# A change to a kernel

A Trainium2 kernel in raw Bass. Each change is traced through the code before it is run; then its result is given, and at the end why.

## The inputs

From the reference program:

~~~python
kernel_name = 'mk_flamingo_gated_d4_seqx_r8_6b1b33'
~~~

The reference program's inputs, by name, type and shape:

~~~text
x: float32 [4, 256, 256]
ctx_2048: float32 [4, 512, 256]
mask_BxS2_ik0: int32 [4, 512]
mask_BxS2_bk0: bool [4, 512]
g_xattn: float32 [4]
g_ffn: float32 [4]
L0_xattn_Wq: float32 [256, 256]
L0_xattn_bq: float32 [256]
L0_xattn_Wk: float32 [256, 256]
L0_xattn_bk: float32 [256]
L0_xattn_Wv: float32 [256, 256]
L0_xattn_bv: float32 [256]
L0_xattn_Wo: float32 [256, 256]
L0_xattn_bo: float32 [256]
L0_xattn_ln_gamma: float32 [256]
L0_xattn_ln_beta: float32 [256]
L0_xattn_residual_scale: float32 []
L0_ffn_gate_w: float32 [8, 256]
L0_ffn_w_gate: float32 [8, 256, 176]
L0_ffn_w_up: float32 [8, 256, 176]
L0_ffn_w_down: float32 [8, 176, 256]
L0_ffn_shgate_w: float32 [256]
L0_ffn_shw_gate: float32 [256, 352]
L0_ffn_shw_up: float32 [256, 352]
L0_ffn_shw_down: float32 [352, 256]
L1_ffn_router_w: float32 [256, 8]
L1_ffn_shared_gate: float32 [256, 256]
L1_ffn_shared_up: float32 [256, 256]
L1_ffn_shared_down: float32 [256, 256]
L1_ffn_w_gate: float32 [8, 256, 128]
L1_ffn_w_up: float32 [8, 256, 128]
L1_ffn_w_down: float32 [8, 128, 256]
L2_xattn_wq: float32 [256, 256]
L2_xattn_bq: float32 [256]
L2_xattn_wkv: float32 [512, 256]
L2_xattn_bkv: float32 [512]
L2_xattn_wp: float32 [256, 256]
L2_xattn_bp: float32 [256]
L2_ffn_up_weight: float32 [1024, 256]
L2_ffn_down_weight: float32 [256, 1024]
L2_ffn_up_scale: float32 [1024]
L2_ffn_down_scale: float32 [256]
L2_ffn_output_scale: float32 [1]
L3_xattn_context_lens: int32 [1]
L3_xattn_Wq: float32 [256, 256]
L3_xattn_bq: float32 [256]
L3_xattn_gq: float32 [256]
L3_xattn_Wk: float32 [256, 256]
L3_xattn_bk: float32 [256]
L3_xattn_gk: float32 [256]
L3_xattn_Wv: float32 [256, 256]
L3_xattn_bv: float32 [256]
L3_xattn_Wk_img: float32 [256, 256]
L3_xattn_bk_img: float32 [256]
L3_xattn_gk_img: float32 [256]
L3_xattn_Wv_img: float32 [256, 256]
L3_xattn_bv_img: float32 [256]
L3_xattn_Wo: float32 [256, 256]
L3_xattn_bo: float32 [256]
L3_ffn_gate_w: float32 [16, 256]
L3_ffn_w1: float32 [16, 352, 256]
L3_ffn_w2: float32 [16, 256, 176]
L3_ffn_shared_w1: float32 [704, 256]
L3_ffn_shared_w2: float32 [256, 352]
~~~

## The kernel

This version passes the check below. Parts that the changes do not touch are left out, as marked.

~~~python
from contextlib import ExitStack
import numpy as np
import concourse.bass as bass
from concourse import mybir
F32 = mybir.dt.float32
F32R = mybir.dt.float32r
I32 = mybir.dt.int32
U8 = mybir.dt.uint8
ACT = mybir.ActivationFunctionType
ALU = mybir.AluOpType
AX = mybir.AxisListType
P = 128
D = 256
KC = D // P
B = 4
S = 256
M = 512
T = B * S // P
QT = S // P
KT = M // P
NH = 16
HD = D // NH
NP = NH // 2
G = NH // 4
VW = HD + 1
IMG = 257
HALF = 512
SCALE = 1.0 / HD ** 0.5
EXP50P = float(np.exp(np.float64(50.0)))
EXP50N = float(np.exp(np.float64(-50.0)))
FAR = -float(2.0 ** 100)
# ... lines 32 to 48 left out
NB = 5
# ... lines 50 to 95 left out
HALVES = 2
JJ = NP // HALVES
HALF_UNITS = UNITS_OF_BATCH // HALVES
AUG = 3 * HD
# ... lines 100 to 189 left out
        for part in range(PARTS):
# ... lines 191 to 256 left out
        self.blk, self.steps = blk, order(blk)
# ... lines 258 to 262 left out
        for kind, names in raised.items():
# ... lines 264 to 275 left out
        self.bank, self.before, self.left = {}, {}, {}
# ... lines 277 to 279 left out
        for st in first:
# ... lines 281 to 291 left out
        for st in self.steps + self.late:
# ... lines 293 to 306 left out
        for st in [st for some in self.lead.values() for st in some] + self.steps + self.late:
# ... lines 308 to 312 left out
def flamingo(nc, a, out):
# ... lines 314 to 319 left out
    def sb(name, shape, dt=F32):
        offset = top[0]
        top[0] += -(-size(shape, dt) // 32) * 32
        assert first + top[0] <= nc.sbuf_usable_end, name
        return at(name, offset, shape, dt)
# ... lines 325 to 328 left out
    x = sb("x", [P, T, D])
    ctx_hi = sb("ctx_hi", [P, KC, B * M], F32R)
    ctx_lo = sb("ctx_lo", [P, KC, B * M], F32R)
    KREG = region(32768)
    kst = [at(f"keys{i}", KREG + i * 16384, [P, NP, M], F32R) for i in range(2)]
    cn_raw = at("cn_raw", KREG, [P, 2, KT, D])
    mask_u8 = at("mask_u8", KREG + 16384, [P, B, M], U8)
    mask_row = at("mask_row", KREG + 12288, [P, 2, M], F32R)
    QREG = region(32768)
    qst = [at(f"queries{i}", QREG + i * 16384, [P, 2, NP, S], F32R) for i in range(2)]
    cn_hi = at("cn_hi", QREG, [P, 2, KT, D], F32R)
    cn_lo = at("cn_lo", QREG + 8192, [P, 2, KT, D], F32R)
    VS = NH * VW + 16
    values = sb("values", [P, 2, 5, VS])
# ... lines 343 to 348 left out
    pn = at("pn", KREG + 24576, [P, 2, M])
    pt_lo = at("pt_lo", KREG + 8192, [P, 2, KT, P], F32R)
    bias_raw = at("bias_raw", PREG + 16384, [P, NB, D])
    w_hi = sb("w_hi", [P, 6, KC, D], F32R)
# ... lines 353 to 358 left out
    kt_st = at("keys_turned", SREG, [P, 2, 2, M], F32R)
# ... lines 360 to 368 left out
    gate_raw = sb("gate_raw", [P, KC, 16])
    gate_hi = sb("gate_hi", [P, KC, 16], F32R)
    OREG = region(8192)
    o_t = at("o_t", OREG, [P, G, 2 * S])
    pt_hi = at("pt_hi", OREG, [P, 2, KT, P], F32R)
# ... lines 374 to 387 left out
    ct_raw = [at(f"ct_raw{b}", (PREG, OREG)[b // 2] + b % 2 * 4096, [P, KC, M]) for b in range(B)]
    kn = sb("kn", [P, 2, D])
    bias = sb("bias", [P, NB, D], F32R)
    rows = sb("rows", [P, 4, D])
    xn = sb("xn", [P, QT, D])
    xt_hi = sb("xt_hi", [P, KC, S], F32R)
    xt_lo = sb("xt_lo", [P, KC, S], F32R)
    o_n = sb("o_n", [P, QT, D])
    ot_hi, ot_lo = xt_hi, xt_lo
    o_tmp = sb("o_tmp", [P, D])
    consts = sb("consts", [P, 8])
    is_img, not_img = (consts[:, 4 * i:4 * i + 4] for i in range(2))
    half_rows = sb("half_rows", [P, 2, P], F32R)
    ident_r = sb("ident_r", [P, P], F32R)
    ident = ident_r[:, :].bitcast(F32)
    ident_raw = at("ident_raw", PREG + 22528, [P, P])
    w2_diag = at("w2_diag", KREG + 18432, [P, 4, P])
    nmx = sb("nmx", [P, HALVES, 2, 16])
# ... lines 406 to 411 stand in the diff
    mv = sb("mv", [P, T, 2])
    ve = sb("ve", [P, T])
    rstd = sb("rstd", [P, T])
# ... lines 415 to 423 stand in the diff
    res_scale = scal[:, 0:1]
    psum_cm = nc.psum_tensor("psum", [P, 8, 512], F32)
    ctx = ExitStack()
    psum = ctx.enter_context(psum_cm)
    sems = {}
    def sem(name):
        if name not in sems:
            sems[name] = ctx.enter_context(nc.semaphore(name))
        return sems[name]
    kd = nc.dram_tensor("keys_out", (B, 2, 2, HD, NP, M), F32, kind="Internal").ap()
    qd = nc.dram_tensor("queries_out", (B, 2, 3, HD, NP, S), F32, kind="Internal").ap()
    nd = nc.dram_tensor("maxima_out", (B, HALVES, 64, P), F32, kind="Internal").ap()
# ... lines 436 to 441 stand in the diff
        if kind in plans[blk].total:
            return plans[blk].total[kind]
        return {"xn_done": B, "st_full": UNITS_OF_BATCH * B, "p_exp": UNITS_OF_BATCH * B,
                "p_done": 0 if peak else PARTS * B, "neg_done": HALVES * B if peak else 0, "o_full": PARTS * B,
                "o_done": G * B, "on_done": B if peak else 0, "pw": {0: 2 * B, 2: B, 3: 4 * B}[blk]}[kind]
    counted = {}
    def before_attention(kind, blk):
        if (kind, blk) not in counted:
            counted[kind, blk] = sum(attention_events(kind, g) for g in (0, 2, 3) if g < blk)
        return counted[kind, blk]
    ATTENTION_EVENTS = (
        "xn_done a_full b_full hi_done lo_done ss_done kn_done v_done nm_done dt_done wo_done "
        "st_full p_exp p_done mx_full mx_done o_full o_done neg_done on_done pw_in pw_out").split()
    FF_EVENTS = (
        "f_xn f_xt f_hi f_lo f_rt f_cb f_ct f_cth f_pin f_pout f_gf f_sd f_sw f_uf f_hm f_hh "
        "f_hr f_dd f_w1h f_w1r f_w2h f_w2r f_acc f_gh f_gl f_re f_ree").split()
    MEMORY_EVENTS = ("c_xn c_xt c_hi c_lo c_cnh c_cnl c_sf c_mx c_pn c_tf c_th c_tl c_pv c_x c_pin c_pout "
                     "c_mr q_int q_t q_tc q_diag q_sp q_sc").split()
# ... lines 460 to 468 stand in the diff
    chain = {"dve": 0, "pool": 0}
    def wait(eng, kind, n):
        if isinstance(n, int) and n <= 0:
            return
        eng.wait_ge(sems[kind], n)
    def link(eng, name, ins):
        chain[name] += 1
        ins.then_inc(sems[name], 1)
        eng.wait_ge(sems[name], chain[name])
    def then(ins, kind):
        ins.then_inc(sems[kind], 1)
    def passes(eng, dst, lhs, rhs, start=True, stop=True, groups=KC):
        pairs = [(i, j) for i in range(len(lhs)) for j in range(len(rhs)) if i + j < 2]
        n = 0
        for k in range(groups):
            for i, j in pairs:
                last = eng.matmul(dst, lhs[i](k), rhs[j](k), start=start and n == 0,
                                  stop=stop and n == groups * len(pairs) - 1, skip_group_check=True)
                n += 1
        return last
    zeroed = [0]
    def zero_stack(eng, stack):
        then(eng.memset(stack[:, :].bitcast(F32), 0.0), "q_zeroed")
# ... lines 492 to 500 stand in the diff
        nparts = 2 if two else 1
        plan = plans[blk]
        steps = plan.steps
        score_banks = SCORE_BANKS[blk]
        layer = (0, 2, 3).index(blk)
# ... lines 506 to 546 left out
        def buf(b):
            return (FIRST_BUFFER[blk] + b) % 2
# ... lines 549 to 551 left out
        def add_bias(eng, dst, mat, m=P, stop=True):
            i = BIAS[(blk, mat)]
            return eng.matmul(dst, half_rows[:, i // NB, 0:m], bias[:, i % NB, :], start=False,
# ... lines 555 to 557 left out
        def ctx_cols(b, lo_, hi_):
            return [lambda c: ctx_hi[:, c, b * M + lo_:b * M + hi_],
                    lambda c: ctx_lo[:, c, b * M + lo_:b * M + hi_]]
        def key_bias(m):
            return bias_c[:, (0 if blk == 0 else 4) + m:(0 if blk == 0 else 4) + m + 1]
        def wait_loaded(eng, b, ph):
            eng.wait_ge(sems[f"d_r{buf(b)}{ph}"], landed(blk, b))
            if b < 2:
                wait(eng, f"d_au{buf(b)}", constants(blk, buf(b)))
                eng.wait_ge(sems["q_zeroed"], {0: 2, 2: 3 + b, 3: 4 + min(b, 1)}[blk])
                eng.wait_ge(sems["s_zeroed"], 1)
        def pe(eng):
            def project(mats, dst, mm_lhs):
                for mat, m in mats:
                    last = passes(eng, dst[0:m], mm_lhs(m), parts(mat), stop=(blk, mat) not in BIAS)
                    if (blk, mat) in BIAS:
                        last = add_bias(eng, dst[0:m], mat, m)
                return last
            def wait_weights(mat):
# ... lines 577 to 585 left out
                else:
                    eng.wait_ge(sems["w3_l"], {WK: 2, WV: 4, WQ: 5, WO: 6}[mat])
                    eng.wait_ge(sems["bias_l"], 2)
            def keys_turned(st):
# ... lines 590 to 595 left out
                then(passes(eng, bank(st), parts(WK, slice(m * P, (m + 1) * P)), ctx_cols(b, 0, M)), "b_full")
            def token_pair(st, mat, img):
# ... lines 598 to 601 left out
                for k in range(2):
                    kt = 2 * i + k
# ... lines 604 to 678 left out
            def scores(c, u):
# ... lines 680 to 690 left out
                pair, kt = 2 * (part // 2) + k // 2, 2 * (part % 2) + k % 2
                dst = psum[:, score_banks[n % len(score_banks)], :].rearrange("p (h c) -> p h c", c=S)
# ... lines 693 to 770 left out
        def act(eng, between={}):
            def copy_hi(st, fill, dst, src=None):
                filled(eng, fill)
                then(eng.activation(dst, bank(fill) if src is None else src, ACT.Copy), "hi_done")
            def keys_hi(st):
                _, b, i = st
                if b and i == 0:
                    eng.wait_ge(sems["d_kw"], written(b - 1))
                if blk and b == 0 and i == 0:
                    ff_wait(eng, blk - 1, *(("f_xt", 2 * KC) if two else ("f_ct", 2)))
                if blk != 3:
                    fill = ("kt", b, i)
                    filled(eng, fill)
                    then(eng.activation(kt_st[:, i, 1, :], bank(fill), ACT.Identity, bias=key_bias(i)), "hi_done")
# ... lines 785 to 788 left out
            def queries_hi(st):
                b = st[1]
                if b:
                    eng.wait_ge(sems["d_qw"], written(b - 1))
# ... lines 793 to 799 left out
                for m in range(2):
                    ins = eng.activation(qt_st[:, m, 0, :], bank(fill)[:, m * S:(m + 1) * S], ACT.Identity,
                                         bias=bias_c[:, 2 + m:3 + m])
                then(ins, "hi_done")
            def turned_hi(st, fill, dst):
                wait_readers(eng, st, ("q", "wo"))
                copy_hi(st, fill, dst[:, :, :].rearrange("p c t -> p (c t)"))
# ... lines 807 to 815 left out
            def values_of(st):
# ... lines 817 to 821 left out
                def put(slot, kts, scale=1.0):
                    src = bank(fill)[:, kts[0] * D:(kts[-1] + 1) * D].rearrange("p (s h c) -> p s h c", c=HD, h=NH)
                    dst = values[:, b % 2, slot:slot + len(kts), 0:NH * VW].rearrange(
                        "p s (h c) -> p s h c", c=VW)[:, :, :, 0:HD]
                    return eng.activation(dst, src, ACT.Copy, scale=scale)
                if two and i == 1:
# ... lines 828 to 832 left out
            def maxima_turned(st):
                _, b, ph = st
                n = HALVES * (B * (layer - 1) + b) + ph
                if n:
                    eng.wait_ge(sems["d_nw"], 16 * n)
                filled(eng, ("nt", b, ph))
                rows_ = 32 * nparts
                then(eng.activation(nm_st[0:rows_, :], bank(("nt", b, ph))[0:rows_, 0:P], ACT.Copy), "nm_done")
            def exponentials(c, u):
# ... lines 842 to 862 stand in the diff
                    eng.wait_ge(sems["ct_l"], B - 1)
                if g == 0 and c:
                    filled(eng, ("dt", c - 1, QT - 1, nparts - 1))
                wd = nparts * S
                then(eng.activation(o_t[:, g, 0:wd], psum[:, SUM_BANK, 0:wd], ACT.Copy), "o_done")
# ... lines 868 to 895 left out
            def begin():
                if two:
                    for v_buf in range(2):
                        eng.activation(values[:, v_buf, 2, 0:NH * VW].rearrange("p (h c) -> p h c", c=VW)[:, :, HD],
                                       is_img[:, 2:3].to_broadcast([P, NH]), ACT.Copy)
            return Run(do, begin)
        def pool_root(eng, n, src, dst, width, times=None):
            w(eng, "pw_in", n + 1)
            ins = eng.tensor_tensor(dst, src, half_neg[:, 0:width], ALU.pow)
            if times is not None:
                link(eng, "pool", ins)
                ins = eng.tensor_tensor(dst, dst, times, ALU.mult)
            then(ins, "pw_out")
        def pool(eng, between={}):
            def move(dst, src, name):
                eng.dma_start(dst, src).then_inc(sems[name], 16)
            def wait_buffer(b, ph):
                if b > 1:
                    w(eng, "st_full", UNITS_OF_BATCH * (b - 2) + HALF_UNITS * (ph + 1))
            def constant_rows(b):
                for m in range(2):
                    r, n = 64 * m + AUG, HD - 1 if two else HD
                    src = a["aug_k"][layer, 0:n].rearrange("r (one c) -> r one c", one=1)
                    move(kst[buf(b)][r:r + n, :, :], src.to_broadcast([n, NP, M]), f"d_au{buf(b)}")
# ... lines 920 to 925 stand in the diff
                pairs = slice(JJ * ph, JJ * (ph + 1))
                for m in range(2):
# ... lines 928 to 933 stand in the diff
                if blk and b == 0:
                    eng.wait_ge(sems["d_aq"], 16 * B)
                pairs = slice(JJ * ph, JJ * (ph + 1))
                slots = 3 if peak else 2
                for m in range(2):
                    src, r = qd[b, m, 0:slots, :, pairs, :].rearrange("s r j c -> (s r) j c"), 64 * m
                    move(qst[buf(b)][r:r + HD, m, pairs, :], src[0:HD], f"d_r{buf(b)}{ph}")
                    move(qst[buf(b)][r + HD:r + HD * (slots + 1), m, pairs, :], src, f"d_r{buf(b)}{ph}")
            def maxima_in(b, ph):
                eng.wait_ge(sems["d_nw"], 16 * (HALVES * (B * (layer - 1) + b) + ph + 1))
                pairs = slice(JJ * ph, JJ * (ph + 1))
                n = 2 * nparts
                turned = nd[b, ph, 0:32 * nparts, :].rearrange("(m r j q) c -> m r j (q c)", m=2, r=n, q=QT)
                for m in range(2):
                    r = 64 * m + AUG
                    move(qst[buf(b)][r:r + n, m, pairs, :], turned[m], f"d_nr{ph}")
            n = 0
            def do(st):
# ... lines 952 to 958 stand in the diff
                    constant_rows(st[1])
                elif st[0] == "kr":
                    keys_in(st[1], st[2])
                elif st[0] == "qr":
# ... lines 963 to 982 left out
            def clear_second():
                wait(eng, "f_acc", ACC_DONE[blk])
                zero_stack(eng, qst[buf(1)])
                constant_rows(1)
            return Run(do)
        def dve(eng, between={}):
            roots = [0]
            root_of = {}
            def dl(ins):
                link(eng, "dve", ins)
# ... lines 993 to 996 left out
            def quantize(src, slot):
# ... lines 998 to 1000 left out
                dl(eng.tensor_scalar(sc, sc, 1.0 / 127.0, 1e-8, ALU.mult, ALU.max))
                dl(eng.reciprocal(inv, sc))
                for qt in range(QT):
                    ins = eng.tensor_scalar(src[:, qt, :], src[:, qt, :], small[:, slot + 2 + qt:slot + 3 + qt],
                                            MAGIC, ALU.mult, ALU.add)
# ... lines 1006 to 1024 left out
            def lm(st):
# ... lines 1026 to 1029 left out
                for qt in range(QT):
                    ins = eng.tensor_scalar(xn[:, qt, :], x[:, QT * b + qt, :], mv[:, qt, 0:1],
                                            rstd[:, qt:qt + 1], ALU.subtract, ALU.mult)
# ... lines 1033 to 1036 left out
            def mean_square(st):
# ... lines 1038 to 1040 left out
                ask_root(eng.tensor_scalar(rms[:, 1, pair], rms[:, 0, pair], 1.0 / D, RMS_EPS, ALU.mult, ALU.add),
                         st)
            def normal(st):
# ... lines 1044 to 1047 left out
                if two:
# ... lines 1049 to 1054 left out
                    for k in range(2):
                        ins = eng.scalar_tensor_tensor(kn[:, k, :], bank(fill)[:, k * D:(k + 1) * D],
                                                       rms[:, 2, 2 * i + k:2 * i + k + 1],
                                                       rows[:, gains[k], :], ALU.mult, ALU.mult)
# ... lines 1059 to 1076 left out
                    ins = eng.scalar_tensor_tensor(kt_st[:, i, 0, :], bank(("kt", b, i)), key_bias(i),
                                                   kt_st[:, i, 1, :].bitcast(F32), ALU.add, ALU.subtract)
# ... lines 1079 to 1131 left out
            def divide(st):
# ... lines 1133 to 1145 left out
                dst = o if part == 0 else o_tmp[:, :].rearrange("p (h c) -> p h c", c=HD)
# ... lines 1147 to 1215 left out
            def do(st):
# ... lines 1217 to 1222 left out
                elif st[0] == "fx":
                    eng.wait_ge(sems["d_kw"], written(B - 1))
                    ff_parts[blk].normalize(eng, 0)
                elif st[0] == "fe":
                    if st[1] == 0:
                        w(eng, "st_full", UNITS_OF_BATCH * (B - 1))
                    if st[1] == 0 and blk != 2:
                        eng.wait_ge(sems["d_qw"], written(B - 1))
# ... lines 1231 to 1261 left out
        def sp(eng, first_weights, between={}):
            def move(dst, src, name):
                eng.dma_start(dst, src).then_inc(sems[name], 16)
# ... lines 1265 to 1294 left out
        if kind in ("f_gf", "f_hm", "f_hh", "f_hr", "f_dd", "f_w1h", "f_w2h"):
            return n
        if kind in ("f_xt", "f_hi", "f_lo"):
            return 2 * KC
        if kind in ("f_xn", "f_acc"):
            return T
        if kind in ("f_pin", "f_pout"):
            return 2
        if kind in ("f_d0", "f_d1"):
# ... lines 1304 to 1306 left out
        if kind in ("d_fw0", "d_fw1"):
# ... lines 1308 to 1311 left out
        return sum(counts(g, kind) for g in range(f))
# ... lines 1313 to 1320 left out
    class Part:
# ... lines 1322 to 1355 left out
        def turned_hi(self, eng, h, c, bank):
            self.w(eng, "f_xt", KC * h + c + 1)
            then(eng.activation(self.tensors["xh"][h][:, c, :], psum[:, bank, :], ACT.Copy), "f_hi")
            if h == 0 and c == 1 and not self.sign:
                eng.wait_ge(sems["d_gate"], 16 * (ROUTED.index(self.f) + 1))
# ... lines 1361 to 1436 left out
    def feed_forward(f):
        part = ff_parts[f]
# ... lines 1439 to 1454 left out
        def steps(step, first, last, hooks=None):
# ... lines 1456 to 1461 left out
            pairs = (last - n + 1) // 2
# ... lines 1463 to 1497 left out
        def pe(eng, heads=None, lead=None):
# ... lines 1499 to 1568 left out
        def act(eng, heads=None, lead=None):
# ... lines 1570 to 1623 left out
        def pool(eng, heads=None, lead=None, extra=None):
# ... lines 1625 to 1652 left out
        def dve(eng, heads=None, lead=None):
# ... lines 1654 to 1718 left out
        def load_tile(eng, n, tile, slot):
            for name, free, (c0, c1) in zip("ud", ("f_w1h", "f_w2h") if sign else ("f_w1r", "f_w2r"), pieces):
# ... lines 1721 to 1726 left out
                eng.dma_start(raw(n, slot)[:, c0:c1], blocks[bass.ds(tile, 1), :, c0:c1].rearrange(
                    "one p c -> p (one c)")).then_inc(sems[f"d_f{name}{slot}"], 16)
# ... lines 1729 to 1731 left out
        def weights_out(eng, h):
# ... lines 1733 to 1738 left out
            eng.dma_start(runs[e0:e1, :].rearrange("(e g) c -> e g c", g=each),
                          src.to_broadcast([spec["E"], each, HALF])).then_inc(sems["d_wm"], 16)
            s0, s1 = (0, e0) if e0 else (e1, ends)
            src = combine[h][spec["E"]:spec["E"] + 1, :].rearrange("e (one c) -> e one c", one=1)
            eng.dma_start(runs[s0:s1, :].rearrange("(one g) c -> one g c", one=1),
                          src.to_broadcast([1, s1 - s0, HALF])).then_inc(sems["d_wm"], 16)
        def load_weights(eng, n, tile, slot, h):
            w(eng, "f_sw", n - 1)
            if isinstance(n, int) and SHARED_FIRST[f] and n % tiles < FFN[f]["HS"] // P:
                eng.dma_start(ff_w[:, slot, :], a["one"].to_broadcast([P, HALF])).then_inc(sems[f"d_fw{slot}"], 16)
                return
            src = wm[f][h][bass.ds(tile, 1), :, :].rearrange("one g (r c) -> (one g) r c", r=1)
            eng.dma_start(ff_w[:, slot, :], src.to_broadcast([RUNS, RUN, HALF])).then_inc(sems[f"d_fw{slot}"], 16)
# ... lines 1752 to 1761 left out
        def sp(eng, first, last):
            def load(n, slot, some, _):
                h = half_of(some)
                load_tile(eng, n, n - tiles * h, slot)
                if not sign:
                    load_weights(eng, n, n - tiles * h, slot, h)
# ... lines 1768 to 1785 left out
    def memory_pe(eng):
# ... lines 1787 to 1794 left out
        def scores(i):
# ... lines 1796 to 1798 left out
            dst = psum[:, 4 + i % 2, :]
# ... lines 1800 to 1861 left out
    def memory_act(eng):
# ... lines 1863 to 1876 left out
        def main():
            for i in range(T + 1):
                if i < T:
                    wait(eng, "c_mx", i + 1)
                    wait(eng, "c_tf", i - 1)
                    then(eng.activation(pn[:, i % 2, :], psum[:, 4 + i % 2, :], ACT.Exp, scale=1.0 / 16.0,
                                        bias=small[:, 2 * (i % 2):2 * (i % 2) + 1],
# ... lines 1884 to 1910 left out
    def memory_dve(eng):
# ... lines 1912 to 1938 left out
        def ahead(name):
# ... lines 1940 to 1944 left out
            elif name == "round":
                for j in range(4):
                    ins = eng.tensor_scalar(flat[:, j, :], flat[:, j, :], small[:, 20 + j:21 + j], MAGIC,
                                            ALU.mult, ALU.add)
                dl(ins)
                then(eng.tensor_scalar(flat, flat, -MAGIC, 127.0, ALU.add, ALU.min), "q_int")
            elif name == "diag":
                for j in range(4):
                    ins = eng.tensor_scalar(w2_diag[:, j, :], ident, small[:, 16 + j:17 + j], None, ALU.mult)
# ... lines 1954 to 1971 left out
            elif name == "mask":
                eng.wait_ge(sems["d_mask1"], 16)
                dl(eng.memset(mask_row[:, :, :].bitcast(F32), 0.0))
                for b in range(B):
                    r = slice(64 * (b % 2), 64 * (b % 2) + 1)
                    last = eng.tensor_scalar(mask_row[r, b // 2, :], mask_u8[r, b, :], -1.0, -FAR, ALU.add, ALU.mult)
                then(last, "c_mr")
            elif name == "kept":
                dl(eng.tensor_reduce(small[:, 8:8 + B], mask_u8[:, :, :], AX.X, ALU.max))
                dl(eng.tensor_scalar(small[:, 8:8 + B], small[:, 8:8 + B], g_all[:, 1:2], None, ALU.mult))
        def main():
            for i in range(T + 2):
                if i < T:
# ... lines 1985 to 1988 left out
                    then(eng.tensor_scalar(m, m, 1.0 / 16.0, None, ALU.mult), "c_mx")
# ... lines 1990 to 1994 left out
                if 1 <= i <= T:
                    wait(eng, "c_th", i)
                    then(eng.tensor_tensor(pt_lo[:, (i - 1) % 2].rearrange("p c t -> p (c t)"),
                                           psum[:, 6 + (i - 1) % 2, :],
                                           pt_hi[:, (i - 1) % 2].rearrange("p c t -> p (c t)").bitcast(F32),
                                           ALU.subtract), "c_tl")
# ... lines 2001 to 2006 left out
                    dl(eng.tensor_tensor(inv, inv, small[:, 8 + b:9 + b], ALU.mult))
                if i in (3, 5):
                    context_lo((i + 1) // 2)
                if i >= 2:
                    t = i - 2
                    wait(eng, "c_pv", t + 1)
                    then(eng.scalar_tensor_tensor(x[:, t, :], psum[:, t % 2, 0:D], small[:, 4 + t % 2:5 + t % 2],
                                                  x[:, t, :], ALU.mult, ALU.add), "c_x")
# ... lines 2015 to 2033 left out
    def _(eng):
        def load(dst, src, name):
            eng.dma_start(dst, src).then_inc(sems[name], 16)
        def spread_row(dst, src, name):
            load(dst, src.rearrange("(one n) -> one n", one=1).to_broadcast([P, D]), name)
        x_rows = a["x"].rearrange("(b t p) n -> b p t n", p=P, t=QT)
        def context_and_tokens(b):
            load(ct_raw[b][:, :, :], a["ctx_t"][:, :, b * M:(b + 1) * M], f"d_ct{b}")
            load(x[:, QT * b:QT * (b + 1), :], x_rows[b], f"d_x{b}")
        def more():
            spread_row(rows[:, 0, :], a["L0_xattn_ln_gamma"], "d_rows0")
# ... lines 2045 to 2050 stand in the diff
        load(bias_c[:, :], a["bias_cols"], "d_ident")
        load(x[:, 0:QT, :], x_rows[0], "d_x0")
# ... lines 2053 to 2058 stand in the diff
        for i, r in enumerate((0, 32, 64, 96)):
            load(bias_raw[r:r + 1, :, :], a["biases"][i // 2:i // 2 + 1, :, :], "d_bias")
        def rest():
            context_and_tokens(2)
            context_and_tokens(3)
            load(w_raw[:, WO], a["w0"][:, WO], "d_w03")
        def rows_of_queries():
            for b in range(B):
                src = a["aug_q"].rearrange("r (one c) -> r one c", one=1)
                load(qd[b, :, 2].rearrange("m r j c -> r m (j c)"), src.to_broadcast([HD, 2, NP * S]), "d_aq")
        load(gate_raw[:, :, :], a["gate0"], "d_gate")
# ... lines 2070 to 2079 left out
        eng.wait_ge(sems["aug_done"], 1)
        load(kept, keep_rows, "d_kept")
        load(w2_nat[:, :, :, :], a["w2_nat"], "d_w2n")
# ... lines 2083 to 2085 left out
        cn_rows = a["ctx"].rearrange("(b t p) n -> b p t n", p=P, t=KT)
        for i, m in enumerate((WK, WV)):
            load(w_raw[:, m], a["w2"][:, m - 1], "d_w2")
# ... lines 2089 to 2093 left out
        for b in range(2):
            load(cn_raw[:, b], cn_rows[b], f"d_cn{b}")
            ff[0][4](eng, 12 + b, 12 + b)
        load(mask_u8[:, :, :], a["mask_row"].to_broadcast([P, B, M]), "d_mask1")
        ff[0][4](eng, 14, 2 * TILES[0] - 1)
        for b in range(2, B):
            eng.wait_ge(sems["c_cnl"], b - 1)
            load(cn_raw[:, b % 2], cn_rows[b], f"d_cn{b % 2}")
# ... lines 2102 to 2105 left out
        load(gate_raw[:, :, :], a["gate1"], "d_gate")
        eng.wait_ge(sems["d_rows3a"], 32)
        load(rows[0:1, R3_MIX, :], a["L3_xattn_gk_img"].rearrange("(one n) -> one n", one=1), "d_rows3a")
        for m in (WKI, WVI):
            load(w_raw[:, m], a["w3"][:, m], f"d_w3{m}")
# ... lines 2111 to 2115 left out
        for m in (WK, WV):
            load(w_raw[:, m], a["w3"][:, m], f"d_w3{m}")
# ... lines 2118 to 2124 left out
        for i, m in enumerate((WQ, WO)):
            load(w_raw[:, m], a["w3"][:, m], f"d_w3{m}")
# ... lines 2127 to 2130 left out
        load(gate_raw[:, :, :], a["gate3"], "d_gate")
# ... lines 2132 to 2135 left out
        for t in range(T):
            eng.wait_ge(sems["f_acc"], 3 * T + t + 1)
            load(out_rows[t], x[:, t, :], "d_out")
        eng.wait_ge(sems["d_out"], 16 * T)
    @block.gpsimd
    def _(eng):
        eng.memset(half_neg[:, :], -0.5)
        zero_stack(eng, qst[1])
        zero_stack(eng, kst[1])
# ... lines 2145 to 2151 stand in the diff
                eng.dma_start(dst, src).then_inc(sems["d_small"], 16)
            link(eng, "pool", eng.memset(values[:, :, :, :], 0.0))
            for buf in range(2):
                one = values[:, buf, 0:4, 0:NH * VW].rearrange("p s (h c) -> p s h c", c=VW)[:, :, :, HD]
                eng.memset(one, 1.0)
            eng.wait_ge(sems["d_ident"], 48)
            for buf in range(2):
                mixed = values[:, buf, 4, 0:NH * VW].rearrange("p (h c) -> p h c", c=VW)[:, :, HD]
                ins = eng.tensor_copy(mixed, not_img[:, 2:3].to_broadcast([P, NH]))
# ... lines 2161 to 2164 left out
        def split(m, done):
            link(eng, "pool", eng.tensor_copy(w_hi[:, m], w_raw[:, m]))
            then(eng.tensor_tensor(w_lo[:, m], w_raw[:, m], w_hi[:, m].bitcast(F32), ALU.subtract), done)
        def weights2(i):
            eng.wait_ge(sems["d_w2"], 32)
            split((WK, WV)[i], "w2_l")
        def weights3(mats):
            for m in mats:
                eng.wait_ge(sems[f"d_w3{m}"], 16)
                split(m, "w3_l")
# ... lines 2175 to 2178 left out
        zero_stack(eng, qst[FIRST_BUFFER[2]])
# ... lines 2180 to 2186 left out
    def _(eng):
# ... lines 2188 to 2190 left out
        def context(b):
            eng.wait_ge(sems[f"d_ct{b}"], 16)
            then(eng.activation(ctx_hi[:, :, b * M:(b + 1) * M], ct_raw[b][:, :, :], ACT.Copy), "ct_h")
        def values_matrix():
            context(1)
            w_part(WV)
            eng.wait_ge(sems["d_bias"], 80)
            then(eng.activation(bias[:, :, :], bias_raw[:, :, :], ACT.Copy), "bias_h")
            eng.wait_ge(sems["v_init"], 1)
# ... lines 2200 to 2206 stand in the diff
        w_part(WK)
        context(0)
        w_part(WQ)
        eng.wait_ge(sems["d_ident"], 48)
        heads0 = attend[0][1](eng, {("qe", 0): values_matrix, ("sc", 0, 3): others, ("sc", 0, 7): last})
# ... lines 2212 to 2218 left out
        ff[2][1](eng, heads2, heads3)
        heads3.main()
        ff[3][1](eng, heads3)
    @block.vector
    def _(eng):
# ... lines 2224 to 2229 stand in the diff
                then(eng.memset(half_rows[64 * r:64 * r + 64, half, :].bitcast(F32), float(r == half)), "ones_done")
        eng.wait_ge(sems["d_ident"], 48)
        then(eng.tensor_copy(ident_r[:, :], ident_raw[:, :]), "ones_done")
        then(eng.memset(nm_hl[:, :, :].bitcast(F32), 0.0), "ones_done")
        w_part(1, WK)
        def queries_matrix():
            eng.wait_ge(sems["ct_h"], 1)
            then(eng.tensor_tensor(ctx_lo[:, :, 0:M], ct_raw[0][:, :, :], ctx_hi[:, :, 0:M].bitcast(F32),
                                   ALU.subtract), "ct_l0")
            w_part(2, WQ)
        def context(b):
            eng.wait_ge(sems["ct_h"], b + 1)
            cols = slice(b * M, (b + 1) * M)
            then(eng.tensor_tensor(ctx_lo[:, :, cols], ct_raw[b][:, :, :], ctx_hi[:, :, cols].bitcast(F32),
                                   ALU.subtract), "ct_l")
        def values_matrix():
# ... lines 2246 to 2248 left out
            for r in (32, 96):
                then(eng.tensor_tensor(bias[r:r + 1, :], bias_raw[r:r + 1, :], bias[r:r + 1, :].bitcast(F32),
                                       ALU.subtract), "bias_l")
            masks()
        def others():
            context(2)
            context(3)
            eng.wait_ge(sems["g_tanh"], 1)
# ... lines 2257 to 2265 stand in the diff
            eng.wait_ge(sems["d_bias"], 80)
            link(eng, "dve", eng.tensor_scalar(keep_rows, keep_rows, small[0:KT, 0:1], small[0:KT, 1:2],
                                               ALU.is_lt, ALU.max))
            link(eng, "dve", eng.tensor_scalar(keep_rows, keep_rows, 1.0, -FAR, ALU.subtract, ALU.mult))
            link(eng, "dve", eng.tensor_scalar(keep3[:, :], not_img, none, None, ALU.mult))
            then(eng.tensor_scalar(keep3[:, :], keep3[:, :], -1.0, 1.0, ALU.mult, ALU.add), "aug_done")
            eng.wait_ge(sems["aug_done"], 1)
# ... lines 2273 to 2299 left out
def kernel(**inputs):
# ... lines 2301 to 2303 left out
    def chunks(m):
        return m.reshape(KC, P, -1).transpose(1, 0, 2)
    def tiles_of(f, gate, up, down):
# ... lines 2307 to 2311 left out
        for t in range(n):
            cols = slice(t * P, (t + 1) * P)
            out[t, :, BG:BG + D] = chunks(gate[:, cols]).reshape(P, D)
            out[t, :, BU:BU + D] = chunks(up[:, cols]).reshape(P, D)
            out[t, :, BD:BD + D] = down[cols]
        return out
    def units(m):
        return m.transpose(1, 0, 2).reshape(D, -1)
    turned = np.array([(2 * j + m) * HD + r for m in range(2) for r in range(HD) for j in range(NP)])
    arrays = {}
    arrays["x"] = v["x"].reshape(B * S, D)
    arrays["ctx"] = v["ctx_2048"].reshape(B * M, D)
    arrays["ctx_t"] = chunks(arrays["ctx"].T)
    arrays["w0"] = np.stack([chunks(v["L0_xattn_Wq"].T[:, turned]), chunks(v["L0_xattn_Wk"].T[:, turned]),
                             chunks(v["L0_xattn_Wv"].T), chunks(v["L0_xattn_Wo"].T)], 1)
    wkv, bkv = v["L2_xattn_wkv"], v["L2_xattn_bkv"]
    arrays["w2"] = np.stack([chunks(wkv[0:D].T[:, turned]), chunks(wkv[D:2 * D].T)], 1)
    arrays["w2_nat"] = np.stack([chunks(v["L2_xattn_wq"][turned]), chunks(v["L2_xattn_wp"])], 1)
    arrays["w3"] = np.stack([chunks(v["L3_xattn_Wq"][:, turned]), chunks(v["L3_xattn_Wk"][:, turned]),
                             chunks(v["L3_xattn_Wv"]), chunks(v["L3_xattn_Wo"]),
                             chunks(v["L3_xattn_Wk_img"][:, turned]), chunks(v["L3_xattn_Wv_img"])], 1)
    arrays["biases"] = np.stack([
# ... lines 2334 to 2336 left out
    arrays["bias_cols"] = np.concatenate([m[turned].reshape(2, P).T for m in (
        v["L0_xattn_bk"], v["L0_xattn_bq"], bkv[0:D])], 1)
    key = np.arange(M).reshape(KT, P).T
    image = (key < IMG).astype(np.float32)
    aug_k = np.zeros((3, HD, M), np.float32)
    aug_k[1, 0:2] = 1.0
    for half in range(2):
        aug_k[2, 2 * half] = np.arange(M) < IMG
        aug_k[2, 2 * half + 1] = np.arange(M) >= IMG
    arrays["aug_k"] = aug_k
    arrays["aug_q"] = np.pad(np.ones((1, NP * S), np.float32), ((HD - 1, 0), (0, 0)))
    arrays["ident"] = np.eye(P, dtype=np.float32)
# ... lines 2349 to 2355 stand in the diff
    arrays["residual_scale"] = v["L0_xattn_residual_scale"].reshape(1, 1)
    arrays["output_scale"] = v["L2_ffn_output_scale"].reshape(1, 1)
    for name in ("L0_xattn_ln_gamma", "L0_xattn_ln_beta", "L2_xattn_bp", "L2_ffn_down_scale"):
        arrays[name] = v[name]
    for name in ("L2_xattn_bq", "L3_xattn_gq", "L3_xattn_gk", "L3_xattn_gk_img"):
        arrays[name] = v[name][turned]
    gate0 = np.concatenate([v["L0_ffn_gate_w"].T, v["L0_ffn_shgate_w"][:, None]], 1)
    for f, m in ((0, gate0), (1, v["L1_ffn_router_w"]), (3, v["L3_ffn_gate_w"].T)):
        arrays[f"gate{f}"] = chunks(np.pad(m, ((0, 0), (0, 16 - m.shape[1]))))
    arrays["ff0"] = tiles_of(
        0, np.concatenate([units(v["L0_ffn_w_gate"]), v["L0_ffn_shw_gate"]], 1),
        np.concatenate([units(v["L0_ffn_w_up"]), v["L0_ffn_shw_up"]], 1),
        np.concatenate([v["L0_ffn_w_down"].reshape(-1, D), v["L0_ffn_shw_down"]], 0))
    arrays["ff1"] = tiles_of(
        1, np.concatenate([v["L1_ffn_shared_gate"], units(v["L1_ffn_w_gate"])], 1),
        np.concatenate([v["L1_ffn_shared_up"], units(v["L1_ffn_w_up"])], 1),
        np.concatenate([v["L1_ffn_shared_down"], v["L1_ffn_w_down"].reshape(-1, D)], 0))
    arrays["one"] = np.ones((1, HALF), np.float32)
    H3, HS3 = FFN[3]["H"], FFN[3]["HS"]
    w1, sw1 = v["L3_ffn_w1"].transpose(0, 2, 1), v["L3_ffn_shared_w1"].T
    arrays["ff3"] = tiles_of(
        3, np.concatenate([units(w1[:, :, 0:H3]), sw1[:, 0:HS3]], 1),
        np.concatenate([units(w1[:, :, H3:]), sw1[:, HS3:]], 1),
        np.concatenate([v["L3_ffn_w2"].transpose(0, 2, 1).reshape(-1, D), v["L3_ffn_shared_w2"].T], 0))
    up, down = v["L2_ffn_up_weight"].T, v["L2_ffn_down_weight"].T
    arrays["ff2"] = np.concatenate([
        up.reshape(KC, P, TILES[2], P).transpose(2, 1, 0, 3).reshape(TILES[2], P, D),
        v["L2_ffn_up_scale"].reshape(TILES[2], P, 1), down.reshape(TILES[2], P, D)], 2)
    nc = bacc.Bacc("TRN2", target_bir_lowering=False, num_devices=1)
    given, aps = {}, {}
    for name, value in arrays.items():
        value = np.ascontiguousarray(value)
        given[f"in_{name}"] = value
        aps[name] = nc.dram_tensor(f"in_{name}", value.shape, mybir.dt.from_np(value.dtype),
                                   kind="ExternalInput").ap()
    out = nc.dram_tensor("out", (B * S, D), F32, kind="ExternalOutput").ap()
    flamingo(nc, aps, out)
    r = run_bass_kernel_spmd(nc, [given], core_ids=[0])
    return r.results[0]["out"].reshape(B, S, D)
~~~

## The check

Each version is built for the chip and then run in the instruction-level simulator with its race detector on. The run must end, and the outputs must be finite and agree with the reference within bounds. A version can fail by a data race, a semaphore race, a deadlock, NaN or inf, wrong values, a read of memory that it has not written, or a refusal by the build. The simulator fills memory that was never written with NaN and refuses most reads of bytes that still belong to an earlier tile. The race detector takes semaphore waits and drains, with what follows from them, as order. Queue order serves between TensorE's matmuls and transposes, except in the row-tile case below; on another engine it does not order a compute instruction's write after an earlier compute instruction's read, whatever the distance. It also counts as data races, when nothing orders them, two engines on one PSUM bank and 32-partition quadrant, reads included; two matmuls from different row tiles of one tiling mode into one bank and quadrant; and two Pool instructions in which different Q7 cores both read or both write the same 16 partitions, the cores being counted from each operand's start partition. A wait on an engine's compute instruction covers its earlier compute instructions. Most reads of SBUF or PSUM bytes last written under another tensor's name are refused, padding included.

## Change 1, to the kernel above

~~~diff
--- before.py
+++ after.py
@@ -406,6 +406,8 @@
     nm_hl = sb("nm_hl", [P, HALVES, P], F32R)
     nm_st = sb("nm_st", [64, P], F32R)
     keep_rows = nm_st[0:KT, :].bitcast(F32)
+    mask_rows = nm_st[32:32 + B * KT, :].bitcast(F32)
+    mask_i = o_tmp[32:32 + B * KT, 0:P].bitcast(I32)
     bias_c = sb("bias_c", [P, 6])
     g_all = sb("g_all", [P, 8])
     stat = sb("stat", [P, 8, 6])
@@ -415,9 +417,7 @@
     half_neg = sb("half_neg", [P, T])
     rms = sb("rms", [P, 3, 6])
     small = sb("small", [P, 64])
-    aug0 = sb("aug0", [P, B * KT])
     keep3 = sb("keep3", [P, KT])
-    mask_i = sb("mask_i", [P, B * KT], I32)
     lens_i = sb("lens_i", [P, 1], I32)
     fscale = sb("fscale", [P, 2])
     scal = sb("scal", [P, 3])
@@ -436,6 +436,7 @@
     wm = {f: [nc.dram_tensor(f"weights_out{f}{h}", (TILES[f], RUNS, HALF), F32, kind="Internal").ap() for h in range(2)]
           for f in ROUTED}
     kept = nc.dram_tensor("kept", (KT, P), F32, kind="Internal").ap()
+    masked = nc.dram_tensor("masked", (B, M), F32, kind="Internal").ap()
     plans = {blk: Plan(blk) for blk in (0, 2, 3)}
     def attention_events(kind, blk):
         peak = blk != 0
@@ -460,9 +461,9 @@
     LOADS = ([f"d_x{b}" for b in range(B)] + [f"d_ct{b}" for b in range(B)] + [f"d_w0{m}" for m in range(4)] +
              [f"d_w3{m}" for m in range(6)] +
              ("d_small d_ident d_bias d_w2 d_w2n d_rows0 d_rows2 d_rows3 d_rows3a d_gate d_mask1 d_down d_fu0 d_fu1 d_fd0 d_fd1 d_fw0 d_fw1 d_wm "
-              "d_cn0 d_cn1 d_out d_kw d_qw d_nw d_r00 d_r01 d_r10 d_r11 d_nr0 d_nr1 d_kept d_aq d_au0 d_au1").split())
+              "d_cn0 d_cn1 d_out d_kw d_qw d_nw d_r00 d_r01 d_r10 d_r11 d_nr0 d_nr1 d_kept d_mask0 d_masked d_aq d_au0 d_au1").split())
     START = ("v_init ct_l0 ones_done beta_used bp_used z_done g_tanh ct_h ct_l w0_h w0_l bias_h bias_l w2_l "
-             "w3_l aug_done q_zeroed s_zeroed").split()
+             "w3_l aug_done mask_done q_zeroed s_zeroed").split()
     CHAINS = ["dve", "pool"]
     for name in ATTENTION_EVENTS + FF_EVENTS + MEMORY_EVENTS + LOADS + START + CHAINS:
         sem(name)
@@ -492,9 +493,10 @@
         zeroed[0] += 1
         eng.wait_ge(sems["q_zeroed"], zeroed[0])
     def landed(blk, b):
-        return 16 * 8 * (B // 2 * (0, 2, 3).index(blk) + b // 2 + 1)
+        masks = B // 2 if blk else b // 2 + 1
+        return 16 * (8 * (B // 2 * (0, 2, 3).index(blk) + b // 2 + 1) + 2 * masks)
     def constants(blk, which):
-        return 16 * ({0: 2, 2: 4, 3: 8}[blk] - 2 * which)
+        return 16 * ({0: 4, 2: 6, 3: 10}[blk] - 2 * which)
     def attention(blk):
         peak = blk != 0
         two = blk == 3
@@ -842,21 +844,15 @@
                 n = UNITS_OF_BATCH * c + u
                 w(eng, "st_full", n + 1)
                 if blk == 0 and n == 0:
-                    eng.wait_ge(sems["aug_done"], 1)
                     eng.wait_ge(sems["ct_l"], 1)
                 if blk == 0 and n == 2 * 4:
                     eng.wait_ge(sems["bias_l"], 2)
                 if u % 4 == 0:
                     w(eng, "o_full", n // 4 - 2)
-                part, k = divmod(u, 4)
-                kt = 2 * (part % 2) + k % 2
+                k = u % 4
                 dst = probs[:, n // 4 % 3, k % 2, 2 * (k // 2):2 * (k // 2) + 2, :].rearrange("p h c -> p (h c)")
                 src = psum[:, score_banks[n % len(score_banks)], :]
-                if blk == 0:
-                    ins = eng.activation(dst, src, ACT.Exp, scale=SCALE, bias=aug0[:, KT * c + kt:KT * c + kt + 1])
-                else:
-                    ins = eng.activation(dst, src, ACT.Exp, scale=SCALE)
-                then(ins, "p_exp")
+                then(eng.activation(dst, src, ACT.Exp, scale=SCALE), "p_exp")
             def evacuate(c, g):
                 w(eng, "o_full", PARTS * c + 2 * (g + 1))
                 if blk == 0 and c == 0 and g == 0:
@@ -920,6 +916,11 @@
                     if two:
                         src = kept.rearrange("(r one) c -> r (one c)", r=1).rearrange("r (one c) -> r one c", one=1)
                         move(kst[buf(b)][r + n:r + HD, :, :], src.to_broadcast([1, NP, M]), f"d_au{buf(b)}")
+            def ones_row(b):
+                src = a["aug_q"][HD - 1:HD].rearrange("r (j c) -> r j c", j=NP)
+                for m in range(2):
+                    r = 64 * m + AUG + HD - 1
+                    move(qst[buf(b)][r:r + 1, m, :, :], src, f"d_au{buf(b)}")
             def keys_in(b, ph):
                 wait_buffer(b, ph)
                 eng.wait_ge(sems["d_kw"], written(b))
@@ -928,6 +929,13 @@
                     src, r = kd[b, m, :, :, pairs, :].rearrange("s r j c -> (s r) j c"), 64 * m
                     move(kst[buf(b)][r:r + 2 * HD, pairs, :], src, f"d_r{buf(b)}{ph}")
                     move(kst[buf(b)][r + 2 * HD:r + AUG, pairs, :], src[HD:2 * HD], f"d_r{buf(b)}{ph}")
+                if blk == 0:
+                    if b == 0:
+                        eng.wait_ge(sems["d_masked"], 16)
+                    src = masked[b:b + 1, :].rearrange("r (one c) -> r one c", one=1).to_broadcast([1, JJ, M])
+                    for m in range(2):
+                        r = 64 * m + AUG + HD - 1
+                        move(kst[buf(b)][r:r + 1, pairs, :], src, f"d_r{buf(b)}{ph}")
             def queries_in(b, ph):
                 wait_buffer(b, ph)
                 eng.wait_ge(sems["d_qw"], written(b))
@@ -952,7 +960,12 @@
                 nonlocal n
                 if st[0] == "au" and blk and st[1] == 1:
                     pass
-                elif st[0] == "au" and (blk or st[1]):
+                elif st[0] == "au" and blk == 0:
+                    if st[1]:
+                        eng.wait_ge(sems["s_zeroed"], 1)
+                        constant_rows(st[1])
+                    ones_row(st[1])
+                elif st[0] == "au":
                     if two and st[1] == 0:
                         attention_over(eng, 2, "st_full")
                         eng.wait_ge(sems["d_kept"], 16)
@@ -2045,6 +2058,7 @@
             spread_row(rows[:, 1, :], a["L0_xattn_ln_beta"], "d_rows0")
             spread_row(rows[:, R3_KI, :], a["L3_xattn_gk_img"], "d_rows3a")
             spread_row(rows[:, R3_MIX, :], a["L3_xattn_gk"], "d_rows3a")
+        load(mask_i, a["mask_keys"], "d_mask0")
         load(w_raw[:, WK], a["w0"][:, WK], "d_w01")
         load(ident_raw[:, :], a["ident"], "d_ident")
         load(consts[:, :], a["consts"], "d_ident")
@@ -2053,6 +2067,8 @@
         load(ct_raw[0][:, :, :], a["ctx_t"][:, :, 0:M], "d_ct0")
         load(w_raw[:, WQ], a["w0"][:, WQ], "d_w00")
         context_and_tokens(1)
+        eng.wait_ge(sems["mask_done"], 1)
+        load(masked.rearrange("b (k p) -> (b k) p", p=P), mask_rows, "d_masked")
         load(w_raw[:, WV], a["w0"][:, WV], "d_w02")
         load(keep_rows, a["text_at"], "d_bias")
         eng.wait_ge(sems["z_done"], 1)
@@ -2145,7 +2161,7 @@
         def start():
             eng.wait_ge(sems["xn_done"], 1)
             then(eng.memset(bias_raw[:, :, :], 0.0), "z_done")
-            for dst, src in ((mask_i[:, :], a["mask_keys"]), (lens_i[:, :], a["lens"].to_broadcast([P, 1])),
+            for dst, src in ((lens_i[:, :], a["lens"].to_broadcast([P, 1])),
                              (g_all[:, :], a["gates"].to_broadcast([P, 8])),
                              (scal[:, 0:1], a["residual_scale"].to_broadcast([P, 1])),
                              (scal[:, 1:2], a["output_scale"].to_broadcast([P, 1]))):
@@ -2200,7 +2216,7 @@
         def others():
             context(2)
             context(3)
-            eng.wait_ge(sems["d_small"], 16 * 5)
+            eng.wait_ge(sems["d_small"], 16 * 4)
             then(eng.activation(g_all[:, :], g_all[:, :], ACT.Tanh), "g_tanh")
         def last():
             w_part(WO)
@@ -2224,6 +2240,9 @@
         def w_part(n, m):
             eng.wait_ge(sems["w0_h"], n)
             then(eng.tensor_tensor(w_lo[:, m], w_raw[:, m], w_hi[:, m].bitcast(F32), ALU.subtract), "w0_l")
+        eng.wait_ge(sems["d_mask0"], 16)
+        link(eng, "dve", eng.tensor_scalar(mask_rows, mask_i, 0.5, 1.0, ALU.is_gt, ALU.subtract))
+        then(eng.tensor_scalar(mask_rows, mask_rows, -FAR, None, ALU.mult), "mask_done")
         then(eng.memset(qst[0][:, :].bitcast(F32), 0.0), "s_zeroed")
         for half in range(2):
             for r in range(2):
@@ -2257,9 +2276,7 @@
             link(eng, "dve", eng.tensor_scalar(scal[:, 0:1], scal[:, 0:1], 0.0, 0.3, ALU.max, ALU.min))
             link(eng, "dve", eng.tensor_tensor(scal[:, 2:3], scal[:, 1:2], g_all[:, 6:7], ALU.mult))
         def masks():
-            eng.wait_ge(sems["d_small"], 16 * 5)
-            link(eng, "dve", eng.tensor_scalar(aug0[:, :], mask_i[:, :], 0.5, 1.0, ALU.is_gt, ALU.subtract))
-            link(eng, "dve", eng.tensor_scalar(aug0[:, :], aug0[:, :], -FAR, None, ALU.mult))
+            eng.wait_ge(sems["d_small"], 16 * 4)
             lens, none = small[:, 0:1], small[:, 1:2]
             link(eng, "dve", eng.tensor_copy(lens, lens_i[:, :]))
             link(eng, "dve", eng.tensor_scalar(none, lens, 0.5, None, ALU.is_lt))
@@ -2349,7 +2366,7 @@
     arrays["consts"] = np.concatenate([
         image, 1 - image], 1)
     arrays["text_at"] = np.where(key < IMG, -2.0 ** 30, key - IMG).astype(np.float32).T
-    arrays["mask_keys"] = v["mask_BxS2_ik0"].reshape(B * KT, P).T
+    arrays["mask_keys"] = v["mask_BxS2_ik0"].reshape(B * KT, P)
     arrays["mask_row"] = v["mask_BxS2_bk0"].reshape(1, B, M)
     arrays["lens"] = v["L3_xattn_context_lens"].reshape(1, 1)
     arrays["gates"] = np.concatenate([v["g_xattn"], v["g_ffn"]]).reshape(1, 8)
~~~

### Trace

1. Diff in order.
 - `mask_rows` = `nm_st[32:48]` and `mask_i` = `o_tmp[32:48, 0:128]`, as I32. `aug0` and the old `mask_i` (64 bytes per partition each) go.
 - New DRAM tensor `masked` (4, 512); new semaphores `d_mask0`, `d_masked`, `mask_done`.
 - `landed` and `constants` get new totals.
 - `exponentials` loses its bias and its `aug_done` wait.
 - `ones_row` writes `qst` rows 63 and 127. `keys_in` in block 0 writes `kst` rows 63 and 127 from `masked`. The "au" step is rewritten.
 - SP loads `mask_i` first and stores `masked` after `mask_done`.
 - The `d_small` target drops from 80 to 64.
 - VectorE computes `mask_rows` at the head of its block; `masks()` loses two instructions.
 - `mask_keys` is now (16, 128).

2. Names and shapes. `nm_st` is `[64, P]`, so rows 32:48 fit, and `keep_rows` uses rows 0:4, which are disjoint. `mask_i` has 16 rows of 128 int32, matching `reshape(B * KT, P)`. Both VectorE operands start at partition 32, so no quadrants mix. `masked.rearrange("b (k p) -> (b k) p")` gives [16, 128]. The views are bitcasts of `nm_st` and `o_tmp`, as `keep_rows` already is of `nm_st`. SBUF use shrinks.

3. Does the head of VectorE deadlock? It waits `d_mask0` at 16, from SP's load ahead of `w_raw`, `ident` and the rest. `mask_done` follows, and SP waits for it only after `context_and_tokens(1)`. SP has then already issued what VectorE needed. No cycle appears.

4. Values: `(mask > 0.5) - 1` gives 0 or -1, and times `-FAR` = 2^100 gives 0 or -2^100. `link` orders the first instruction before the second. `aug_q[15]` is ones, so the score gains 0 or -2^100, and the exponential of the latter is 0. The old bias had the same meaning.

5. Reuse of `o_tmp` and `nm_st`. The `mask_i` read is covered by `link`, whose wait precedes any later VectorE write of `o_tmp`. `maxima_turned` writes `nm_st` only in layers 1 and 2, long after the Pool waited `d_masked` and PE waited on transfers issued after it.

6. `d_small`: the list now has lens, gates and two scales, 4 x 16 = 64. Both printed waits say `16 * 4`. The removed `aug_done` wait on ScalarE guarded `aug0`, which no longer exists; SP keeps its own before `load(kept, keep_rows, ...)`.

7. `landed`. Per batch and half, `keys_in` made 4 moves and `queries_in` 4; block 0 adds 2. Batch 0: 16 x (8 + 2) = 160. Batch 2: 16 x (16 + 4) = 320. Block 2, batch 0: 16 x (24 + 4) = 448, since each buffer saw two masked batches. All agree.

8. `constants` reveals the buffer order. In the old code block 0 ran "au" only for batch 1, with 2 moves, and the totals were 32 for buffer 0 and 0 for buffer 1. Were `buf(0)` 0, batch 0 would wait for 32 that nothing had yet supplied. So `buf(0)` = 1 and `buf(1)` = 0. New: buffer 1 gets `ones_row(0)`, 2 moves, 32. Buffer 0 gets `constant_rows(1)` and `ones_row(1)`, 4 moves, 64. `constants(0, .)` = 64 and 32. Block 2 adds 2 each, giving 96 and 64; block 3 adds 4 each, giving 160 and 128. Consistent.

9. Is `ones_row` ordered after the zeroing? Batch 0 writes `qst[1]`, which `zero_stack(eng, qst[1])` cleared with a wait on `q_zeroed`. Batch 1 writes `qst[0]`, cleared by VectorE, behind `wait_ge(sems["s_zeroed"], 1)`. In block 0 `queries_in` writes rows r to r+47 (`slots` 2), so row 63 survives into batches 2 and 3.

10. Is the mask row of the keys ordered against other writers of row 63? For batch 0 in `kst[1]`, the Pool's `zero_stack(eng, kst[1])` waits for its memset, and no `constant_rows(0)` runs. That buffer is clean.

11. Batch 1, `kst[0]`: `constant_rows(1)` has `r, n = 64 * m + AUG, HD - 1 if two else HD`. In block 0, `two` is false, so n = 16 and r = 48 or 112. It writes rows 48..63 and 112..127, all 8 pairs, with zeros, raising `d_au0`. Then `keys_in(1, ph)` writes `r = 64 * m + AUG + HD - 1` = 63 and 127, pairs 0..3 or 4..7, raising `d_r0{ph}`. The same bytes are written by two DMAs.

12. What stands between them? `keys_in` runs `wait_buffer(1, ph)`, which does nothing for b = 1, then `wait_ge(sems["d_kw"], written(b))`. The `d_masked` wait is only at b == 0 and concerns the DRAM source. None is on `d_au0`. Could `d_kw` imply it? It counts key stores to DRAM, whose producers do not read `kst[0]`. The printed wait on `d_au{buf(b)}` is in `wait_loaded`, before PE's scores of batch 1, after both DMAs have been issued; it orders the reader, not one write against the other.

13. Does issuing both from the Pool order them? The Trainium skill's DMA page says a later descriptor's completion does not show that an earlier one has finished writing, and that nothing orders DMAs across the 16 engines; only the completion semaphore does. The program itself waits `d_rows3a` at 32 before overwriting row `R3_MIX` with another SP load. So step 11 is a write-write race: zeros may land last and unmask keys of batch 1.

14. Remaining: batch 3 rewrites row 63 of `kst[0]` after `st_full`, by which time PE has waited on `d_au0`, so that pair is ordered. Block 2's `constant_rows` lies behind unprinted steps of `do`; not judged.

15. Weighing: counts, shapes, values and deadlock close. The one fault is the pair `constant_rows(1)` and the mask move of `keys_in(1, ph)` on `kst[0]` rows 63 and 127, with no wait between on any schedule. The forecast is a data race, reported before any effect on the output matters.

Verdict before the run: it fails with a data race (chance of passing: 8 in 100).

### Result

The version failed with a data race.

~~~text
RaceCondition: Single-core race (core 0)
WRITE(keys0_52) without proper synchronization with prior op WRITE(keys0_52) that updates d_au0 to 16, but this WRITE only waited on d_au0 >= 0. Both are SDMA packets (numbered per (queue, engine) ring, over the whole run, in the order their producers registered them): prior is packets on SWDGE queue 0 (qPoolDynamic) engines 0,1,2,3,4,5,6,7,8,9,10,11,12,13,14,15 (#6 on engine 0); current is packets on SWDGE queue 0 (qPoolDynamic) engines 0,1,2,3,4,5,6,7,8,9,10,11,12,13,14,15 (#38 on engine 0): the two DMAs spray these bytes over their engines differently (or the simulator does not know which e [cut]
Prior Instruction I-989 :  PL DMACopy wait:S[s_zeroed]>=1 out=[dt.float32r@keys0_52_set+196608:[[4096, 16], [512, 8], [1, 512]]] in=[dt.float32@in_aug_k_set:[[512, 16], [0, 8], [1, 512]]] queue=qPoolDynamic mode=Copy oob_is_err=True cce_op=AluOpType.bypass single_packet=False ant_dge_precooked=False  update:S[d_au0]+=16
Current Instruction I-1031 :  PL DMACopy out=[dt.float32r@keys0_52_set+258048:[[4096, 1], [512, 4], [1, 512]]] in=[dt.float32@masked_set+512:[[512, 1], [0, 4], [1, 512]]] queue=qPoolDynamic mode=Copy oob_is_err=True cce_op=AluOpType.bypass single_packet=False ant_dge_precooked=False  update:S[d_r00]+=16
~~~

## Trying a fix

Steps 11 to 13 found it: I-989, raising `d_au0`, writes `keys0` rows 48 to 63 (196608 / 4096 = 48); I-1031, raising `d_r00`, writes row 63 (258048 / 4096). Block 0 must leave rows 63 and 127 to `keys_in`, which fills them wholly; the message is cut.

~~~diff
--- before.py
+++ after.py
@@ -911,5 +911,5 @@
             def constant_rows(b):
                 for m in range(2):
-                    r, n = 64 * m + AUG, HD - 1 if two else HD
+                    r, n = 64 * m + AUG, HD if blk == 2 else HD - 1
                     src = a["aug_k"][layer, 0:n].rearrange("r (one c) -> r one c", one=1)
                     move(kst[buf(b)][r:r + n, :, :], src.to_broadcast([n, NP, M]), f"d_au{buf(b)}")
~~~

In block 0 the constants now end at rows 62 and 126, so the two writes are disjoint. `keys_in` writes rows 63 and 127 for every pair before its half is read, leaving no unwritten bytes. The number of moves, hence every count, stays; blocks 2 and 3 keep their rows. The remaining risk is a fault hidden behind the first, such as the reuse of `nm_st` or `o_tmp`, or the unprinted waits before the rows of block 2. Chance of passing: 85 in 100.

The patched version passed the check.

The pass confirms that 15 constant rows in block 0 end the race and hide no second fault that the check finds; the patched version was not run on a chip. The patch cures the fault, with every count kept. "Block 0 must leave rows 63 and 127 to `keys_in`" is too strong: a wait on `d_au0` before the mask moves of batch 1 would also order the writes. No other printed place needs the same mend.

## Why change 1 failed

The rule is the Trainium skill's DMA page: two DMAs issued from one queue are not ordered in their writes, and sharing the queue is no substitute for a wait on the first one's completion semaphore. So a chip could be harmed too (not run): zeros of `aug_k` landing last would unmask keys of batch 1. The passing kernel held the same 16-row line, but there no other printed line wrote row 63 or 127 of `kst[0]` in block 0.

The trace in hindsight. The forecast before the first run was right, by the true cause: steps 11 to 13 decide the case, and they hold. The totals of steps 7 and 8 come out the same when recounted. Step 8 inferred `buf(1)` = 0 from the constants, since `FIRST_BUFFER` is left out; the message confirms it, with `keys0_52` and `d_au0` for batch 1. Step 14 left the unprinted part of `do` in block 2 open; the patched version leaves `n` there at 16 and passed. That pass bears out the totals and the `s_zeroed` order in the simulator.

To carry over. When a change gives one row of a buffer a new DMA writer, recount the rows that the older DMA into that buffer covers, and look for a wait on that DMA's completion semaphore before the new write, even if both are issued from one queue.
